# A change to a kernel

A Trainium2 kernel in raw Bass. Each change is traced through the code before it is run; then its result is given, and at the end why.

## The inputs

The reference program's inputs, by name, type and shape:

~~~text
L0_attn_x: float32 [4, 1024, 256]
L0_attn_Wq: float32 [256, 256]
L0_attn_Wk: float32 [256, 64]
L0_attn_Wv: float32 [256, 64]
L0_attn_Wo: float32 [256, 256]
L0_ffn_router_weight: float32 [16, 256]
L0_ffn_router_bias: float32 [16]
L0_ffn_w_gate: float32 [16, 128, 256]
L0_ffn_w_up: float32 [16, 128, 256]
L0_ffn_w_down: float32 [16, 256, 128]
~~~

## The kernel

This version passes the check below. Parts that the changes do not touch are left out, as marked.

~~~python
from contextlib import ExitStack
import concourse.bass as bass
from concourse import mybir
F32 = mybir.dt.float32
F32R = mybir.dt.float32r
BF16 = mybir.dt.bfloat16
ALU = mybir.AluOpType
ACT = mybir.ActivationFunctionType
AX_X = mybir.AxisListType.X
P = 128
BANK = 512
LN_EPS = 1e-5
ROUTED_SCALE = 2.5
NEG_INF = -1.0e9
Q_PARTS = (0, 0, 1, 1, 0, 2)
K_PARTS = (0, 1, 0, 1, 2, 0)
def build_layer(nc, x, wq, wk, wv, wo, wr, bias, wg, wu, wd, out):
    NB, SEQ, D = x.shape
    T = NB * SEQ
    NT = T // P
    KC = D // P
    KV = wk.shape[1]
    HD = 16
    NH = D // HD
    NG = KV // HD
    REP = NH // NG
    E, _, I = wg.shape
    EG, PG = 4, E // 4
    NBLK = T // BANK
    TB = BANK // P
    SCALE = float(HD) ** -0.5
    NPART = len(Q_PARTS)
    KROWS = NPART * HD
    NGRP = NB * NG
    KT = SEQ // P
    QB = SEQ // BANK
    STEPS = QB * KT
    UNITS = STEPS * REP
    PAIRS = REP * KT
    MX_STEPS = 13
    RING = 3
    WA = D + 2 * KV + E
    VR = KV + E
    WE = KC * I * 2 + D
    x_t = x.rearrange("b s d -> (b s) d").rearrange("(t p) d -> p t d", p=P)
    out_t = out.rearrange("b s d -> (b s) d").rearrange("(t p) d -> p t d", p=P)
    q_parts = nc.dram_tensor("q_parts", [3, NB * D, SEQ], BF16, kind="Internal").ap()
    k_parts = nc.dram_tensor("k_parts", [3, NB * KV, SEQ], BF16, kind="Internal").ap()
    attn_num = nc.dram_tensor("attn_num", [NB * D, SEQ], F32, kind="Internal").ap()
    attn_sum = nc.dram_tensor("attn_sum", [NB * D, SEQ], F32, kind="Internal").ap()
    with ExitStack() as ctx:
        def sb(name, shape, dt, scope=ctx):
            return scope.enter_context(nc.sbuf_tensor(name, shape, dt))
        def sem(name):
            return ctx.enter_context(nc.semaphore(name))
        psum = ctx.enter_context(nc.psum_tensor("psum", [P, 8 * BANK], F32))
        banks = [psum[:, BANK * i:BANK * (i + 1)] for i in range(8)]
        X = sb("X", [P, NT, D], F32)
# ... lines 59 to 67 left out
        earlier = sb("earlier", [P, EG, EG], F32)
# ... lines 69 to 72 left out
        sa = ExitStack()
# ... lines 74 to 76 left out
        wo_sb = sb("wo_sb", [P, KC, D], F32, sa)
        xn = sb("xn", [P, TB, D], F32, sa)
        stats = sb("stats", [P, NT, 6], F32, sa)
        mv = sb("mv", [P, NT, 2], F32, sa)
        var_eps = sb("var_eps", [P, NT], F32, sa)
        std = sb("std", [P, NT], F32, sa)
        rstd0 = sb("rstd0", [P, NT], F32, sa)
        newton = sb("newton", [P, NT], F32, sa)
        rstd = sb("rstd", [P, NT], F32, sa)
        part = [[sb(f"part{i}_{j}", [P, BANK], BF16, sa) for j in range(3)] for i in range(3)]
        rest = [sb(f"rest_{j}", [P, BANK], F32, sa) for j in range(3)]
        sa.close()
        sc = ExitStack()
        num_sb = sb("num_sb", [P, 2, KC, BANK], F32, sc)
        den_sb = sb("den_sb", [P, 2, KC, BANK], F32, sc)
        attn = sb("attn", [P, KC, BANK], F32, sc)
        attn_hi = sb("attn_hi", [P, KC, BANK], F32R, sc)
        attn_lo = sb("attn_lo", [P, KC, BANK], F32R, sc)
        sc.close()
        sa2 = ExitStack()
        hold = sb("hold", [P, 8200], F32, sa2)
        bb = ExitStack()
        QS = [sb("QS0", [P, REP, SEQ], BF16, bb)]
        KS = [sb(f"KS{p}", [P, SEQ], BF16, bb) for p in range(RING)]
        V = [sb(f"V{p}", [P, KT, 2 * HD], F32, bb) for p in range(RING)]
# ... lines 102 to 106 left out
        O_sb = sb("O_sb", [P, QB, BANK], F32, bb)
# ... lines 108 to 130 left out
        w_loaded = sem("w_loaded")
        consts = sem("consts")
        wa_hi_done, wa_lo_done = sem("wa_hi_done"), sem("wa_lo_done")
        ln_step = sem("ln_step")
        ve_done, std_done, xn_done = sem("ve_done"), sem("std_done"), sem("xn_done")
        tp_done, hi_done, lo_done = sem("tp_done"), sem("hi_done"), sem("lo_done")
        qk_done, vr_done, vr_read = sem("qk_done"), sem("vr_done"), sem("vr_read")
        p1_done, rest_done, p2_done, p3_done = sem("p1_done"), sem("rest_done"), sem("p2_done"), sem("p3_done")
        parts_stored = sem("parts_stored")
# ... lines 140 to 146 left out
        o_done, o_stored = sem("o_done"), sem("o_stored")
        scores_done, route = sem("scores_done"), sem("route")
        attn_loaded = [sem("attn_loaded0"), sem("attn_loaded1")]
        rden_done, attn_done, ahi_done, alo_done = sem("rden_done"), sem("attn_done"), sem("ahi_done"), sem("alo_done")
        y_done, acc_done = sem("y_done"), sem("acc_done")
        we_loaded = [sem("we_loaded0"), sem("we_loaded1")]
        whi_done, wlo_done = sem("whi_done"), sem("wlo_done")
# ... lines 154 to 158 left out
        O0 = 1
        def ring_before(u):
            if u >= 3:
                return u - 2
            return max(v for v in range(UNITS) if v % 3 == u) + 1 - UNITS
        def mx_pairs(step):
            s0, s1 = min(step, MX_STEPS), min(step + 1, MX_STEPS)
            return range(PAIRS * s0 // MX_STEPS, PAIRS * s1 // MX_STEPS)
        def turn(k):
            return k + (k + 1) // 2 if isinstance(k, int) and k < 2 * NBLK else k + NBLK
        def three(pe, psum, lhs, rhs):
            terms = [(l, r) for (lh, ll), (rh, rl) in zip(lhs, rhs) for l, r in ((lh, rh), (lh, rl), (ll, rh))]
            for i, (l, r) in enumerate(terms):
                last = pe.matmul(psum, l, r, start=(i == 0), stop=(i == len(terms) - 1))
            return last
        block = ctx.enter_context(nc.Block())
        @block.sync
        def _(sp):
            for c in range(NBLK):
                sp.dma_start(X[:, TB * c:TB * (c + 1), :], x_t[:, TB * c:TB * (c + 1), :]).then_inc(x_loaded[c], 16)
            for n in range(NBLK):
                for j in range(3):
                    M = P if j < 2 else KV
                    dst, row = (q_parts, D * (n // 2) + P * j) if j < 2 else (k_parts, KV * (n // 2))
                    for i in range(3):
                        sp.wait_ge((p1_done, p2_done, p3_done)[i], 3 * n + j + 1)
                        sp.dma_start(dst[i, row:row + M, BANK * (n % 2):BANK * (n % 2 + 1)],
                                     part[i][j][0:M, :]).then_inc(parts_stored, 16)
            def load_stacks(m, p):
                for s, (i, j) in enumerate(zip(Q_PARTS, K_PARTS)):
                    sp.dma_start(QS[p][HD * s:HD * (s + 1), :, :],
                                 q_parts[i, bass.ds(m * (REP * HD), REP * HD), :].rearrange("(h d) t -> d h t", d=HD)
                                 ).then_inc(stacks_loaded[p], 16)
                    sp.dma_start(KS[p][HD * s:HD * (s + 1), :],
                                 k_parts[j, bass.ds(m * HD, HD), :]).then_inc(stacks_loaded[p], 16)
            def load_v(m, p):
                sp.dma_start(V[p][:, :, 0:HD], V_all[:, bass.ds(m, 1), :, :].rearrange("p m t d -> p (m t) d")
                             ).then_inc(v_loaded[p], 16)
            def negmax(m, p):
                sp.wait_ge(mrows_done, m + 1)
                sp.dma_start(QS[p][KROWS:KROWS + 3, :, :].rearrange("a h (t q) -> a (h t) q", q=P),
                             mrows[:, :]).then_inc(negmax_loaded, 16)
            def next_loads(n, p):
                sp.wait_ge(st_done, UNITS * n + UNITS)
                sp.wait_ge(parts_stored, 16 * 9 * NBLK)
                load_stacks(n + RING, p)
                sp.wait_ge(pv_done, STEPS * n + STEPS + PV0)
                sp.wait_ge(vr_read, 2 * NBLK)
                load_v(n + RING, p)
            sp.wait_ge(parts_stored, 16 * 9 * NBLK)
            sp.wait_ge(vr_read, 2 * NBLK)
            for p in range(RING):
                load_stacks(p, p)
                load_v(p, p)
            negmax(0, 0)
            with sp.Fori(0, NGRP // RING - 1) as i:
                for p in range(RING):
# ... lines 216 to 219 left out
                if n + RING < NGRP:
                    next_loads(n, n % RING)
            num_v = attn_num.rearrange("(b k p) t -> b p k t", p=P, k=KC)
            den_v = attn_sum.rearrange("(b k p) t -> b p k t", p=P, k=KC)
            def load_attn(n):
                b, cols = n // 2, slice(BANK * (n % 2), BANK * (n % 2 + 1))
                sp.wait_ge(o_stored, 16 * 2 * REP * NG * (b + 1))
                sp.dma_start(num_sb[:, n % 2, :, :], num_v[b, :, :, cols]).then_inc(attn_loaded[n % 2], 16)
                sp.dma_start(den_sb[:, n % 2, :, :], den_v[b, :, :, cols]).then_inc(attn_loaded[n % 2], 16)
            def load_expert(e, p):
                w = w_raw[p]
                sp.dma_start(w[:, 0:KC * I].rearrange("p (k i) -> p k i", k=KC),
                             wg[bass.ds(e, 1), :, :].rearrange("e (k p) i -> p (e k) i", p=P)).then_inc(we_loaded[p], 16)
                sp.dma_start(w[:, KC * I:2 * KC * I].rearrange("p (k i) -> p k i", k=KC),
                             wu[bass.ds(e, 1), :, :].rearrange("e (k p) i -> p (e k) i", p=P)).then_inc(we_loaded[p], 16)
                sp.dma_start(w[:, 2 * KC * I:WE],
                             wd[bass.ds(e, 1), :, :].rearrange("e i d -> i (e d)")).then_inc(we_loaded[p], 16)
            load_attn(0)
            load_attn(1)
            load_expert(0, 0)
            load_expert(1, 1)
            def refill(e, p):
                sp.wait_ge(whi_done, e - 1)
                sp.wait_ge(wlo_done, e - 1)
                load_expert(e, p)
            for n in range(2, NBLK):
                sp.wait_ge(attn_done, n - 1)
                load_attn(n)
                if n <= 3:
                    refill(n, n - 2)
            with sp.Fori(2, E // 2) as i:
                for p in range(2):
                    refill(2 * i + p, p)
            for n in range(NBLK):
                sp.wait_ge(acc_done, TB * (turn((E - 1) * NBLK + n) + 1))
                sp.dma_start(out_t[:, TB * n:TB * (n + 1), :], X[:, TB * n:TB * (n + 1), :]).then_inc(stored, 16)
            sp.wait_ge(stored, 16 * NBLK)
        @block.gpsimd
        def _(pool):
            pool.memset(ident[:, :], 0.0).then_inc(consts, 1)
            pool.memset(earlier[:, :, :], 1.0).then_inc(consts, 1)
            for p in range(RING):
                pool.memset(V[p][:, :, HD:2 * HD], 1.0).then_inc(v_loaded[p], 16)
            pool.wait_ge(consts, 2)
            pool.affine_select(out=ident[:, :], in_=ident[:, :], compare_op=ALU.not_equal, fill=1.0, base=0,
                               pattern=[[-1, P]], channel_multiplier=1).then_inc(consts, 1)
            pool.affine_select(out=earlier[:, :, :], in_=earlier[:, :, :], compare_op=ALU.is_gt, fill=0.0, base=0,
                               pattern=[[1, EG], [-1, EG]], channel_multiplier=0).then_inc(consts, 1)
            for n in range(NBLK):
                for j in range(3):
                    M = P if j < 2 else KV
                    u = 3 * n + j
                    if n >= 1:
                        pool.wait_ge(parts_stored, 16 * 9 * n)
                    pool.wait_ge(p2_done, u + 1)
                    pool.wait_ge(rest_done, u + 1)
                    pool.tensor_tensor(part[2][j][0:M, :], rest[j][0:M, :], part[1][j][0:M, :],
                                       ALU.subtract).then_inc(p3_done, 1)
            with pool.Fori(0, NGRP) as n:
                pool.wait_ge(o_done, 2 * n + 2 + O0)
                for r in range(REP):
                    for dst, at in ((attn_num, 2 * HD * r), (attn_sum, 2 * HD * r + HD)):
                        pool.dma_start(dst[bass.ds(n * (REP * HD) + r * HD, HD), :],
                                       O_sb[at:at + HD, :, :]).then_inc(o_stored, 16)
            for n in range(NBLK):
                pool.wait_ge(attn_loaded[n % 2], 32 * (n // 2 + 1))
                pool.wait_ge(rden_done, n + 1)
                if n >= 1:
                    pool.wait_ge(ahi_done, n)
                    pool.wait_ge(alo_done, n)
                pool.tensor_tensor(attn[:, :, :], num_sb[:, n % 2, :, :], den_sb[:, n % 2, :, :], ALU.mult).then_inc(attn_done, 1)
        @block.scalar
        def _(act):
            act.dma_start(wa[:, :, 0:D], wq.rearrange("(k p) n -> p k n", p=P)).then_inc(w_loaded, 16)
            act.dma_start(wa[:, :, D:D + KV], wk.rearrange("(k p) n -> p k n", p=P)).then_inc(w_loaded, 16)
            act.dma_start(wa[:, :, D + KV:D + 2 * KV], wv.rearrange("(k p) n -> p k n", p=P)).then_inc(w_loaded, 16)
            act.dma_start(wa[:, :, D + 2 * KV:WA], wr.rearrange("(k p) n -> p k n", p=P)).then_inc(w_loaded, 16)
            act.dma_start(wo_sb[:, :, :], wo.rearrange("(k p) n -> p k n", p=P)).then_inc(w_loaded, 16)
            act.dma_start(bias_sb[:, :], bias.rearrange("(a n) -> a n", a=1).broadcast_to([P, E])).then_inc(w_loaded, 16)
            def root(c):
                act.wait_ge(ve_done, c + 1)
                act.activation(std[:, TB * c:TB * (c + 1)], var_eps[:, TB * c:TB * (c + 1)], ACT.Sqrt).then_inc(std_done, 1)
            root(0)
            act.wait_ge(w_loaded, 96)
            act.activation(wa_hi[:, :, :], wa[:, :, :], ACT.Copy).then_inc(wa_hi_done, 1)
            act.activation(wo_hi[:, :, :], wo_sb[:, :, :], ACT.Copy).then_inc(wa_hi_done, 1)
            for c in range(NBLK):
                if c + 1 < NBLK:
                    root(c + 1)
                for q in range(2 * c, 2 * c + 2):
                    act.wait_ge(tp_done, q + 1)
                    act.activation(xT_hi[:, :, 2 * P * q:2 * P * (q + 1)],
                                   banks[q % 2].rearrange("p (k t) -> p k t", k=KC), ACT.Copy).then_inc(hi_done, 1)
                for j in range(3):
                    M = P if j < 2 else KV
                    u = 3 * c + j
                    if c >= 1:
                        act.wait_ge(parts_stored, 16 * 9 * c)
                    act.wait_ge(qk_done, u + 1)
                    act.activation(part[0][j][0:M, :], banks[2 + j][0:M, :], ACT.Copy).then_inc(p1_done, 1)
                    act.wait_ge(rest_done, u + 1)
                    act.activation(part[1][j][0:M, :], rest[j][0:M, :], ACT.Copy).then_inc(p2_done, 1)
                act.wait_ge(vr_done, c + 1)
                vr = banks[5 + c % 2][:, 0:TB * VR].rearrange("p (t n) -> p t n", t=TB)
                act.activation(V_all[:, NG * (c // 2):NG * (c // 2 + 1), TB * (c % 2):TB * (c % 2 + 1), :].rearrange("p g t d -> p t g d"),
                               vr[:, :, 0:KV].rearrange("p t (g d) -> p t g d", d=HD), ACT.Copy).then_inc(vr_read, 1)
                act.activation(logits[:, TB * c:TB * (c + 1), :], vr[:, :, KV:VR], ACT.Copy).then_inc(vr_read, 1)
            act.wait_ge(vr_read, 2 * NBLK)
            act.activation(scores[:, :, :], logits[:, :, :], ACT.Sigmoid).then_inc(scores_done, 1)
            def exps(n):
                for s in range(STEPS):
                    for r in range(REP):
                        u = REP * s + r
                        if r == 0:
                            act.wait_ge(pv_done, STEPS * n + s - 1 + PV0)
                        act.wait_ge(st_done, UNITS * n + u + 1)
                        act.activation(probs[s % 2][:, r, :], banks[u % 3][:, :], ACT.Exp, scale=SCALE).then_inc(exp_done, 1)
            with act.Fori(0, NGRP) as n:
                exps(n)
            def hi_of_attn(n):
                act.wait_ge(attn_done, n + 1)
                if n >= 1:
                    act.wait_ge(y_done, 2 * turn(2 * n - 2) + 4)
                act.activation(attn_hi[:, :, :], attn[:, :, :], ACT.Copy).then_inc(ahi_done, 1)
            def w_split(p, loads):
                act.wait_ge(we_loaded[p], loads)
                act.activation(w_hi[p][:, :], w_raw[p][:, :], ACT.Copy).then_inc(whi_done, 1)
            def silu(k, par, first=False):
                act.wait_ge(g_done, k + 1)
                if not first:
                    act.wait_ge(h_done, k - 1)
                act.activation(act_g[par][:, :], banks[par][:, :], ACT.Silu).then_inc(silu_done, 1)
            def hi_of_h(k, par, first=False):
                act.wait_ge(h_done, k + 1)
                if not first:
                    act.wait_ge(y_done, 2 * turn(k - 2) + 2)
                act.activation(h_hi[par][:, :], h[par][:, :], ACT.Copy).then_inc(hhi_done, 1)
# ... lines 357 to 360 left out
            def expert_pair(i, last=False, first=False):
                for p in range(2):
                    for j in range(NBLK):
                        k = 2 * NBLK * i + NBLK * p + j
                        final = last and p == 1
                        if j == 1 and not final:
                            act.wait_ge(y_done, 2 * turn(max(k - 2, 0) if first else k - 2) + 2)
                            w_split(1 - p, 48 * i + 48 * p + 48)
                        if not (final and j == NBLK - 1):
                            silu(k + 1, (j + 1) % 2, first and k == 0)
                            hi_of_h(k + 1, (j + 1) % 2, first and k == 0)
                        if first and j % 2 == 0:
                            hi_of_attn(k // 2)
# ... lines 374 to 378 left out
        def _(dve):
            dve.memset(KS[0][KROWS:P, :], 1.0).then_inc(exp_done, EXP0)
            dve.memset(KS[1][KROWS:P, :], 1.0).then_inc(pv_done, PV0)
            dve.memset(KS[2][KROWS:P, :], 1.0).then_inc(o_done, O0)
            step = [0]
            def link(ins, s=ln_step):
                ins.then_inc(s, 1)
                step[0] += 1
                dve.wait_ge(s, step[0])
            def ln_stats(c):
                tiles = range(TB * c, TB * (c + 1))
                sl = slice(TB * c, TB * (c + 1))
                dve.wait_ge(x_loaded[c], 16)
                for t in tiles:
                    last = dve.bn_stats(stats[:, t, :], X[:, t, :])
                link(last)
                for t in tiles:
                    last = dve.bn_aggr(mv[:, t, :], stats[:, t, :])
                link(last)
                dve.tensor_scalar(var_eps[:, sl], mv[:, sl, 1], LN_EPS, None, ALU.add).then_inc(ve_done, 1)
            def ln_apply(c):
                sl = slice(TB * c, TB * (c + 1))
                dve.wait_ge(std_done, c + 1)
                dve.wait_ge(ve_done, c + 1)
                link(dve.reciprocal(rstd0[:, sl], std[:, sl]))
                link(dve.tensor_tensor(newton[:, sl], rstd0[:, sl], rstd0[:, sl], ALU.mult))
                link(dve.tensor_tensor(newton[:, sl], newton[:, sl], var_eps[:, sl], ALU.mult))
                link(dve.tensor_scalar(newton[:, sl], newton[:, sl], -0.5, 1.5, ALU.mult, ALU.add))
                link(dve.tensor_tensor(rstd[:, sl], rstd0[:, sl], newton[:, sl], ALU.mult))
                for i in range(TB):
                    t = TB * c + i
                    if c >= 1:
                        dve.wait_ge(tp_done, 2 * (c - 1) + i // 2 + 1)
                    dve.tensor_scalar(xn[:, i, :], X[:, t, :], mv[:, t, 0:1], rstd[:, t:t + 1],
                                      ALU.subtract, ALU.mult).then_inc(xn_done, 1)
            ln_stats(0)
            dve.wait_ge(consts, 4)
            dve.tensor_copy(ident_bf[:, :], ident[:, :]).then_inc(consts, 1)
            ln_stats(1)
            ln_apply(0)
            dve.wait_ge(wa_hi_done, 2)
            dve.tensor_tensor(wa_lo[:, :, :], wa[:, :, :], wa_hi[:, :, :].bitcast(F32), ALU.subtract).then_inc(wa_lo_done, 1)
            dve.tensor_tensor(wo_lo[:, :, :], wo_sb[:, :, :], wo_hi[:, :, :].bitcast(F32), ALU.subtract).then_inc(wa_lo_done, 1)
            for c in range(NBLK):
                for q in range(2 * c, 2 * c + 2):
                    dve.wait_ge(hi_done, q + 1)
                    cols = slice(2 * P * q, 2 * P * (q + 1))
                    dve.tensor_tensor(xT_lo[:, :, cols], banks[q % 2].rearrange("p (k t) -> p k t", k=KC),
                                      xT_hi[:, :, cols].bitcast(F32), ALU.subtract).then_inc(lo_done, 1)
                if c + 2 < NBLK:
                    ln_stats(c + 2)
                if c + 1 < NBLK:
                    ln_apply(c + 1)
                for j in range(3):
                    M = P if j < 2 else KV
                    u = 3 * c + j
# ... lines 435 to 437 left out
                    dve.tensor_tensor(rest[j][0:M, :], banks[2 + j][0:M, :], part[0][j][0:M, :],
                                      ALU.subtract).then_inc(rest_done, 1)
            def maxima(m, between=None):
                for v in range(PAIRS):
                    dve.wait_ge(mx_done, PAIRS * m + v + 1)
                    at = BANK * (3 + 2 * (v % 2))
                    dve.tensor_reduce(qmax[:, v:v + 1], psum[:, at:at + 2 * BANK], AX_X, ALU.max).then_inc(mx_read, 1)
                    if between is not None and v == mx_pairs(KT)[-1]:
                        output(between, 0)
                dve.wait_ge(mx_read, PAIRS * m + PAIRS)
                dve.tensor_scalar(mparts[:, 0, :], qmax[:, :], -1.0, None, ALU.mult).then_inc(chain, 1)
                dve.wait_ge(chain, 3 * m + 1)
                dve.scalar_tensor_tensor(out=mrest[:, :], in0=qmax[:, :], scalar=-1.0, in1=mparts[:, 0, :],
                                         op0=ALU.mult, op1=ALU.subtract).then_inc(chain, 1)
                dve.wait_ge(chain, 3 * m + 2)
                dve.tensor_copy(mparts[:, 1, :], mrest[:, :]).then_inc(chain, 1)
                dve.wait_ge(chain, 3 * m + 3)
                dve.tensor_tensor(mparts[:, 2, :], mrest[:, :], mparts[:, 1, :], ALU.subtract).then_inc(mparts_done, 1)
                dve.wait_ge(mT_done, m + 1)
                dve.wait_ge(negmax_loaded, 16 * m)
                dve.tensor_copy(mrows[:, :], banks[3][0:3 * PAIRS, 0:P // 2].bitcast(BF16)).then_inc(mrows_done, 1)
            def output(n, qb):
                dve.wait_ge(pv_done, STEPS * n + KT * (qb + 1) + PV0)
                dve.wait_ge(o_stored, 16 * 2 * REP * n)
                dve.tensor_copy(O_sb[:, qb, :], banks[7]).then_inc(o_done, 1)
# ... lines 463 to 526 left out
            r_(dve.tensor_scalar(cnt[:, 2, :], cnt[:, 2, :], ROUTED_SCALE, None, ALU.mult))
            r_(dve.tensor_tensor(combine[:, :, :], above, cnt[:, 2, :].unsqueeze(2).broadcast_to([P, NT, E]), ALU.mult))
            output(NGRP - 1, 0)
            output(NGRP - 1, 1)
            def inverse(n):
                dve.wait_ge(attn_loaded[n % 2], 32 * (n // 2 + 1))
                dve.reciprocal(den_sb[:, n % 2, :, :], den_sb[:, n % 2, :, :]).then_inc(rden_done, 1)
            def lo_of_attn(n):
                dve.wait_ge(ahi_done, n + 1)
                if n >= 1:
                    dve.wait_ge(y_done, 2 * turn(2 * n - 2) + 4)
                dve.tensor_tensor(attn_lo[:, :, :], attn[:, :, :], attn_hi[:, :, :].bitcast(F32), ALU.subtract).then_inc(alo_done, 1)
            def y(turns, t):
                return banks[4 + 2 * (turns % 2) + t // 2][:, D * (t % 2):D * (t % 2 + 1)]
            added = {}
            def add_attn(n):
                r = turn(2 * n) + 1
                for t in range(TB):
                    dve.wait_ge(y_done, 2 * r + t // 2 + 1)
                    if n in added:
                        dve.wait_ge(acc_done, TB * added[n] + t + 1)
                    xt = X[:, TB * n + t, :]
                    dve.tensor_tensor(xt, y(r, t), xt, ALU.add).then_inc(acc_done, 1)
                added[n] = r
            def w_split(p, count):
                dve.wait_ge(whi_done, count)
                dve.tensor_tensor(w_lo[p][:, :], w_raw[p][:, :], w_hi[p][:, :].bitcast(F32), ALU.subtract).then_inc(wlo_done, 1)
            def gated(k, par, first=False):
                dve.wait_ge(u_done, k + 1)
                dve.wait_ge(silu_done, k + 1)
                if not first:
                    dve.wait_ge(hhi_done, k - 1)
                    dve.wait_ge(hlo_done, k - 1)
                dve.tensor_tensor(h[par][:, :], banks[2 + par][:, :], act_g[par][:, :], ALU.mult).then_inc(h_done, 1)
                dve.wait_ge(hhi_done, k + 1)
                dve.tensor_tensor(h_lo[par][:, :], h[par][:, :], h_hi[par][:, :].bitcast(F32), ALU.subtract).then_inc(hlo_done, 1)
            def add_expert(k, j, e):
                r = turn(k)
                for t in range(TB):
                    dve.wait_ge(y_done, 2 * r + t // 2 + 1)
                    if not isinstance(k, int):
                        dve.wait_ge(acc_done, TB * r + t - TB)
                    elif j in added:
                        dve.wait_ge(acc_done, TB * added[j] + t + 1)
                    tile = TB * j + t
                    dve.scalar_tensor_tensor(out=X[:, tile, :], in0=y(r if isinstance(r, int) else j, t),
                                             scalar=combine[:, tile, bass.ds(e, 1)], in1=X[:, tile, :],
                                             op0=ALU.mult, op1=ALU.add).then_inc(acc_done, 1)
                if isinstance(r, int):
                    added[j] = r
            inverse(0)
            w_split(0, 1)
            gated(0, 0, True)
            def expert_pair(i, last=False, first=False):
                for p in range(2):
                    for j in range(NBLK):
                        k = 2 * NBLK * i + NBLK * p + j
                        final = last and p == 1
                        if j == 1 and not final:
                            w_split(1 - p, 2 * i + p + 2)
                        if not (final and j == NBLK - 1):
                            gated(k + 1, (j + 1) % 2, first and k == 0)
                        if first and j % 2 == 0:
                            lo_of_attn(k // 2)
                        if first and j % 2 == 1 and k // 2 + 1 < NBLK:
                            inverse(k // 2 + 1)
                        add_expert(k, j, 2 * i + p)
                        if first and j % 2 == 0:
                            add_attn(k // 2)
            expert_pair(0, first=True)
            added.clear()
            with dve.Fori(1, E // 2 - 1) as i:
                expert_pair(i)
# ... lines 600 to 603 left out
        def _(pe):
            def transposes(c):
                for q in range(2 * c, 2 * c + 2):
                    if q >= 2:
                        pe.wait_ge(lo_done, q - 1)
                    for t in range(2):
                        pe.wait_ge(xn_done, 2 * q + t + 1)
                        for k in range(KC):
                            at = 2 * P * k + P * t
                            last = pe.transpose(banks[q % 2][:, at:at + P], xn[:, (2 * q + t) % TB, P * k:P * (k + 1)], ident[:, :])
                    last.then_inc(tp_done, 1)
            def xT(k, sl):
                return xT_hi[:, k, sl], xT_lo[:, k, sl]
            def project(c):
                sl = slice(BANK * c, BANK * (c + 1))
                pe.wait_ge(lo_done, 2 * c + 2)
                if c == 0:
                    pe.wait_ge(wa_lo_done, 2)
                for j in range(3):
                    if c >= 1:
                        pe.wait_ge(rest_done, 3 * (c - 1) + j + 1)
                    M = P if j < 2 else KV
                    lhs = [(wa_hi[:, k, P * j:P * j + M], wa_lo[:, k, P * j:P * j + M]) for k in range(KC)]
                    three(pe, banks[2 + j][0:M, :], lhs, [xT(k, sl) for k in range(KC)]).then_inc(qk_done, 1)
                if c >= 2:
                    pe.wait_ge(vr_read, 2 * (c - 1))
                for t in range(TB):
                    at = BANK * c + P * t
                    rhs = [(wa_hi[:, k, D + KV:WA], wa_lo[:, k, D + KV:WA]) for k in range(KC)]
                    last = three(pe, banks[5 + c % 2][:, VR * t:VR * (t + 1)], [xT(k, slice(at, at + P)) for k in range(KC)], rhs)
                last.then_inc(vr_done, 1)
# ... lines 635 to 637 left out
                project(c)
                if c + 1 < NBLK:
                    transposes(c + 1)
            def max_pair(m, p, v):
                head, qt = v // KT, v % KT
                if not isinstance(m, int) or m > 0 or v >= 2:
                    pe.wait_ge(mx_read, PAIRS * m + v - 1)
                    if v == 0:
                        pe.wait_ge(mrows_done, m)
                for half in range(2):
                    last = pe.matmul(banks[3 + 2 * (v % 2) + half], QS[p][0:KROWS, head, P * qt:P * (qt + 1)],
                                     KS[p][0:KROWS, BANK * half:BANK * (half + 1)], start=True, stop=True)
                last.then_inc(mx_done, 1)
            def turn_maxima(m):
                pe.wait_ge(mparts_done, m + 1)
                pe.transpose(banks[3][0:3 * PAIRS, 0:P // 2].bitcast(BF16),
                             mparts[:, :, :].rearrange("p a q -> p (a q)"), ident_bf[:, :]).then_inc(mT_done, 1)
            def values(n, i, p, s):
                kt = s % KT
                pe.wait_ge(exp_done, UNITS * n + REP * (s + 1) + EXP0)
                if kt == 0:
                    pe.wait_ge(o_done, 2 * n + s // KT + O0)
                if s == 0:
                    pe.wait_ge(v_loaded[p], 16 * i + 32)
                for r in range(REP):
                    last = pe.matmul(banks[7][2 * HD * r:2 * HD * (r + 1), :], V[p][:, kt, :], probs[s % 2][:, r, :],
                                     start=(kt == 0), stop=(kt == KT - 1))
                last.then_inc(pv_done, 1)
            def attend(n, i, p, more=True):
# ... lines 667 to 670 left out
                for s in range(STEPS):
                    qb, kt = s // KT, s % KT
                    mx = list(mx_pairs(s)) if more else []
                    for r in range(REP):
                        u = REP * s + r
                        pe.wait_ge(exp_done, UNITS * n + ring_before(u) + EXP0)
                        pe.matmul(banks[u % 3], KS[p][0:KROWS + 3, P * kt:P * (kt + 1)],
                                  QS[p][0:KROWS + 3, r, BANK * qb:BANK * (qb + 1)], start=True, stop=True).then_inc(st_done, 1)
                        if mx and r >= 1:
                            max_pair(n + 1, p1, mx.pop(0))
# ... lines 681 to 683 left out
                        turn_maxima(n + 1)
                values(n, i, p, STEPS - 1)
            pe.wait_ge(stacks_loaded[0], 16 * 2 * NPART)
            for v in range(PAIRS):
                max_pair(0, 0, v)
            turn_maxima(0)
            with pe.Fori(0, NGRP // RING) as i:
# ... lines 691 to 693 left out
            def project_attn(n):
                pe.wait_ge(alo_done, n + 1)
                r = turn(2 * n) + 1
                for t in range(TB):
                    if r >= 2 and t % 2 == 0:
                        pe.wait_ge(acc_done, TB * (r - 2) + t + 2)
                    lhs = [(attn_hi[:, k, P * t:P * (t + 1)], attn_lo[:, k, P * t:P * (t + 1)]) for k in range(KC)]
                    rhs = [(wo_hi[:, k, :], wo_lo[:, k, :]) for k in range(KC)]
                    last = three(pe, banks[4 + 2 * (r % 2) + t // 2][:, D * (t % 2):D * (t % 2 + 1)], lhs, rhs)
                    if t % 2:
                        last.then_inc(y_done, 1)
            def gate_up(k, blk, p, par, first=False):
                sl = slice(BANK * blk, BANK * (blk + 1))
                rhs = [xT(c, sl) for c in range(KC)]
                for m, (read, done) in enumerate(((silu_done, g_done), (h_done, u_done))):
                    if not first:
                        pe.wait_ge(read, k - 1)
                    at = KC * I * m
                    lhs = [(w_hi[p][:, at + I * c:at + I * (c + 1)], w_lo[p][:, at + I * c:at + I * (c + 1)]) for c in range(KC)]
                    three(pe, banks[2 * m + par][:, :], lhs, rhs).then_inc(done, 1)
# ... lines 714 to 729 left out
            def expert_pair(i, last=False, first=False):
                for p in range(2):
                    for j in range(NBLK):
                        k = 2 * NBLK * i + NBLK * p + j
                        final = last and p == 1
                        if not (final and j == NBLK - 1):
                            if j == NBLK - 1:
                                pe.wait_ge(wlo_done, 2 * i + p + 2)
                                gate_up(k + 1, 0, 1 - p, 0)
                            else:
                                gate_up(k + 1, j + 1, p, (j + 1) % 2, first and k == 0)
                        down(k, j, p)
                        if first and j % 2 == 0:
                            project_attn(k // 2)
# ... lines 744 to 747 left out
def kernel(L0_attn_x, L0_attn_Wq, L0_attn_Wk, L0_attn_Wv, L0_attn_Wo, L0_ffn_router_weight, L0_ffn_router_bias,
           L0_ffn_w_gate, L0_ffn_w_up, L0_ffn_w_down):
    import numpy as np
    import concourse.bacc as bacc
    from concourse.bass_utils import run_bass_kernel_spmd
    arrays = {
        "x_in": L0_attn_x, "wq_in": L0_attn_Wq, "wk_in": L0_attn_Wk, "wv_in": L0_attn_Wv, "wo_in": L0_attn_Wo,
        "wr_in": np.transpose(L0_ffn_router_weight), "bias_in": L0_ffn_router_bias,
        "wg_in": np.transpose(L0_ffn_w_gate, (0, 2, 1)), "wu_in": np.transpose(L0_ffn_w_up, (0, 2, 1)),
        "wd_in": np.transpose(L0_ffn_w_down, (0, 2, 1)),
# ... lines 758 to 760 left out
    ins = [nc.dram_tensor(name, a.shape, mybir.dt.from_np(a.dtype), kind="ExternalInput").ap() for name, a in arrays.items()]
    out = nc.dram_tensor("out", arrays["x_in"].shape, F32, kind="ExternalOutput").ap()
# ... lines 763 to 766 left out
~~~

## The check

Each version is built for the chip and then run in the instruction-level simulator with its race detector on. The run must end, and the outputs must be finite and agree with the reference within bounds. A version can fail by a data race, a semaphore race, a deadlock, NaN or inf, wrong values, a read of memory that it has not written, or a refusal by the build. The simulator fills memory that was never written with NaN and refuses most reads of bytes that still belong to an earlier tile.

## Change 1, to the kernel above

~~~diff
--- before.py
+++ after.py
@@ -47,7 +47,8 @@
     q_parts = nc.dram_tensor("q_parts", [3, NB * D, SEQ], BF16, kind="Internal").ap()
     k_parts = nc.dram_tensor("k_parts", [3, NB * KV, SEQ], BF16, kind="Internal").ap()
     attn_num = nc.dram_tensor("attn_num", [NB * D, SEQ], F32, kind="Internal").ap()
-    attn_sum = nc.dram_tensor("attn_sum", [NB * D, SEQ], F32, kind="Internal").ap()
+    attn_sum = nc.dram_tensor("attn_sum", [NB * NH, SEQ], F32, kind="Internal").ap()
+    attn_inv = nc.dram_tensor("attn_inv", [NB * P, SEQ], F32, kind="Internal").ap()
     with ExitStack() as ctx:
         def sb(name, shape, dt, scope=ctx):
             return scope.enter_context(nc.sbuf_tensor(name, shape, dt))
@@ -83,18 +84,21 @@
         rstd0 = sb("rstd0", [P, NT], F32, sa)
         newton = sb("newton", [P, NT], F32, sa)
         rstd = sb("rstd", [P, NT], F32, sa)
+        shift = sb("shift", [P, NT], F32, sa)
         part = [[sb(f"part{i}_{j}", [P, BANK], BF16, sa) for j in range(3)] for i in range(3)]
         rest = [sb(f"rest_{j}", [P, BANK], F32, sa) for j in range(3)]
         sa.close()
         sc = ExitStack()
         num_sb = sb("num_sb", [P, 2, KC, BANK], F32, sc)
-        den_sb = sb("den_sb", [P, 2, KC, BANK], F32, sc)
+        inv_sb = sb("inv_sb", [P, 2, BANK], F32, sc)
+        sums = sb("sums", [P, NB, SEQ * NH // P], F32, sc)
+        inv = sb("inv", [P, NB, SEQ * NH // P], F32, sc)
         attn = sb("attn", [P, KC, BANK], F32, sc)
         attn_hi = sb("attn_hi", [P, KC, BANK], F32R, sc)
         attn_lo = sb("attn_lo", [P, KC, BANK], F32R, sc)
         sc.close()
         sa2 = ExitStack()
-        hold = sb("hold", [P, 8200], F32, sa2)
+        hold = sb("hold", [P, 8240], F32, sa2)
         bb = ExitStack()
         QS = [sb("QS0", [P, REP, SEQ], BF16, bb)]
         KS = [sb(f"KS{p}", [P, SEQ], BF16, bb) for p in range(RING)]
@@ -132,7 +136,7 @@
         consts = sem("consts")
         wa_hi_done, wa_lo_done = sem("wa_hi_done"), sem("wa_lo_done")
         ln_step = sem("ln_step")
-        ve_done, std_done, xn_done = sem("ve_done"), sem("std_done"), sem("xn_done")
+        ve_done, std_done, rstd_done, xn_done = sem("ve_done"), sem("std_done"), sem("rstd_done"), sem("xn_done")
         tp_done, hi_done, lo_done = sem("tp_done"), sem("hi_done"), sem("lo_done")
         qk_done, vr_done, vr_read = sem("qk_done"), sem("vr_done"), sem("vr_read")
         p1_done, rest_done, p2_done, p3_done = sem("p1_done"), sem("rest_done"), sem("p2_done"), sem("p3_done")
@@ -147,7 +151,8 @@
         o_done, o_stored = sem("o_done"), sem("o_stored")
         scores_done, route = sem("scores_done"), sem("route")
         attn_loaded = [sem("attn_loaded0"), sem("attn_loaded1")]
-        rden_done, attn_done, ahi_done, alo_done = sem("rden_done"), sem("attn_done"), sem("ahi_done"), sem("alo_done")
+        sums_loaded, inv_done, inv_stored = sem("sums_loaded"), sem("inv_done"), sem("inv_stored")
+        attn_done, ahi_done, alo_done = sem("attn_done"), sem("ahi_done"), sem("alo_done")
         y_done, acc_done = sem("y_done"), sem("acc_done")
         we_loaded = [sem("we_loaded0"), sem("we_loaded1")]
         whi_done, wlo_done = sem("whi_done"), sem("wlo_done")
@@ -176,7 +181,7 @@
         def _(sp):
             for c in range(NBLK):
                 sp.dma_start(X[:, TB * c:TB * (c + 1), :], x_t[:, TB * c:TB * (c + 1), :]).then_inc(x_loaded[c], 16)
-            for n in range(NBLK):
+            def store_parts(n):
                 for j in range(3):
                     M = P if j < 2 else KV
                     dst, row = (q_parts, D * (n // 2) + P * j) if j < 2 else (k_parts, KV * (n // 2))
@@ -205,11 +210,16 @@
                 sp.wait_ge(pv_done, STEPS * n + STEPS + PV0)
                 sp.wait_ge(vr_read, 2 * NBLK)
                 load_v(n + RING, p)
-            sp.wait_ge(parts_stored, 16 * 9 * NBLK)
-            sp.wait_ge(vr_read, 2 * NBLK)
-            for p in range(RING):
-                load_stacks(p, p)
-                load_v(p, p)
+            for n in range(NBLK):
+                store_parts(n)
+                if n == 1:
+                    sp.wait_ge(parts_stored, 16 * 9 * 2)
+                    for p in range(RING):
+                        load_stacks(p, p)
+                if n == 2:
+                    sp.wait_ge(vr_read, 2 * 2)
+                    for p in range(RING):
+                        load_v(p, p)
             negmax(0, 0)
             with sp.Fori(0, NGRP // RING - 1) as i:
                 for p in range(RING):
@@ -220,12 +230,21 @@
                 if n + RING < NGRP:
                     next_loads(n, n % RING)
             num_v = attn_num.rearrange("(b k p) t -> b p k t", p=P, k=KC)
-            den_v = attn_sum.rearrange("(b k p) t -> b p k t", p=P, k=KC)
+            inv_v = attn_inv.rearrange("(b p) t -> b p t", p=P)
+            sum_c = attn_sum.rearrange("(b h) (s c) -> (h s) b c", b=NB, c=P)
+            inv_c = attn_inv.rearrange("(b d h) (s c) -> b (h s) d c", b=NB, h=NH, c=P)
+            def load_sums(b0, b1):
+                sp.wait_ge(o_stored, 16 * 2 * REP * NG * b1)
+                sp.dma_start(sums[:, b0:b1, :], sum_c[:, b0:b1, :]).then_inc(sums_loaded, 16)
+            def store_inverses(b0, b1, count):
+                sp.wait_ge(inv_done, count)
+                for b in range(b0, b1):
+                    sp.dma_start(inv_c[b], inv[:, b, :].unsqueeze(1).broadcast_to([P, HD // KC, P])).then_inc(inv_stored, 16)
+                sp.wait_ge(inv_stored, 16 * b1)
             def load_attn(n):
                 b, cols = n // 2, slice(BANK * (n % 2), BANK * (n % 2 + 1))
-                sp.wait_ge(o_stored, 16 * 2 * REP * NG * (b + 1))
                 sp.dma_start(num_sb[:, n % 2, :, :], num_v[b, :, :, cols]).then_inc(attn_loaded[n % 2], 16)
-                sp.dma_start(den_sb[:, n % 2, :, :], den_v[b, :, :, cols]).then_inc(attn_loaded[n % 2], 16)
+                sp.dma_start(inv_sb[:, n % 2, :], inv_v[b, :, cols]).then_inc(attn_loaded[n % 2], 16)
             def load_expert(e, p):
                 w = w_raw[p]
                 sp.dma_start(w[:, 0:KC * I].rearrange("p (k i) -> p k i", k=KC),
@@ -234,10 +253,13 @@
                              wu[bass.ds(e, 1), :, :].rearrange("e (k p) i -> p (e k) i", p=P)).then_inc(we_loaded[p], 16)
                 sp.dma_start(w[:, 2 * KC * I:WE],
                              wd[bass.ds(e, 1), :, :].rearrange("e i d -> i (e d)")).then_inc(we_loaded[p], 16)
+            load_expert(0, 0)
+            load_expert(1, 1)
+            load_sums(0, NB - 1)
+            store_inverses(0, NB - 1, 1)
             load_attn(0)
             load_attn(1)
-            load_expert(0, 0)
-            load_expert(1, 1)
+            load_sums(NB - 1, NB)
             def refill(e, p):
                 sp.wait_ge(whi_done, e - 1)
                 sp.wait_ge(wlo_done, e - 1)
@@ -247,6 +269,8 @@
                 load_attn(n)
                 if n <= 3:
                     refill(n, n - 2)
+                if n == 3:
+                    store_inverses(NB - 1, NB, 2)
             with sp.Fori(2, E // 2) as i:
                 for p in range(2):
                     refill(2 * i + p, p)
@@ -275,49 +299,67 @@
                     pool.wait_ge(rest_done, u + 1)
                     pool.tensor_tensor(part[2][j][0:M, :], rest[j][0:M, :], part[1][j][0:M, :],
                                        ALU.subtract).then_inc(p3_done, 1)
-            with pool.Fori(0, NGRP) as n:
-                pool.wait_ge(o_done, 2 * n + 2 + O0)
-                for r in range(REP):
-                    for dst, at in ((attn_num, 2 * HD * r), (attn_sum, 2 * HD * r + HD)):
-                        pool.dma_start(dst[bass.ds(n * (REP * HD) + r * HD, HD), :],
+            num_h = attn_num.rearrange("(b d h) t -> b h d t", b=NB, h=NH)
+            with pool.Fori(0, NB) as b:
+                for g in range(NG):
+                    n = b * NG + g
+                    pool.wait_ge(o_done, 2 * n + 2 + O0)
+                    for r in range(REP):
+                        at = 2 * HD * r
+                        pool.dma_start(num_h[bass.ds(b, 1), REP * g + r, :, :].rearrange("a d t -> (a d) t"),
                                        O_sb[at:at + HD, :, :]).then_inc(o_stored, 16)
+                        pool.dma_start(attn_sum[bass.ds(n * REP + r, 1), :],
+                                       O_sb[at + HD:at + HD + 1, :, :]).then_inc(o_stored, 16)
             for n in range(NBLK):
                 pool.wait_ge(attn_loaded[n % 2], 32 * (n // 2 + 1))
-                pool.wait_ge(rden_done, n + 1)
                 if n >= 1:
                     pool.wait_ge(ahi_done, n)
                     pool.wait_ge(alo_done, n)
-                pool.tensor_tensor(attn[:, :, :], num_sb[:, n % 2, :, :], den_sb[:, n % 2, :, :], ALU.mult).then_inc(attn_done, 1)
+                pool.tensor_tensor(attn[:, :, :], num_sb[:, n % 2, :, :],
+                                   inv_sb[:, n % 2, :].unsqueeze(1).broadcast_to([P, KC, BANK]), ALU.mult).then_inc(attn_done, 1)
         @block.scalar
         def _(act):
             act.dma_start(wa[:, :, 0:D], wq.rearrange("(k p) n -> p k n", p=P)).then_inc(w_loaded, 16)
             act.dma_start(wa[:, :, D:D + KV], wk.rearrange("(k p) n -> p k n", p=P)).then_inc(w_loaded, 16)
             act.dma_start(wa[:, :, D + KV:D + 2 * KV], wv.rearrange("(k p) n -> p k n", p=P)).then_inc(w_loaded, 16)
             act.dma_start(wa[:, :, D + 2 * KV:WA], wr.rearrange("(k p) n -> p k n", p=P)).then_inc(w_loaded, 16)
-            act.dma_start(wo_sb[:, :, :], wo.rearrange("(k p) n -> p k n", p=P)).then_inc(w_loaded, 16)
+            act.dma_start(wo_sb[:, :, :], wo.rearrange("d h n -> (d h) n").rearrange("(k p) n -> p k n", p=P)).then_inc(w_loaded, 16)
             act.dma_start(bias_sb[:, :], bias.rearrange("(a n) -> a n", a=1).broadcast_to([P, E])).then_inc(w_loaded, 16)
             def root(c):
                 act.wait_ge(ve_done, c + 1)
                 act.activation(std[:, TB * c:TB * (c + 1)], var_eps[:, TB * c:TB * (c + 1)], ACT.Sqrt).then_inc(std_done, 1)
+            def normalise(c):
+                act.wait_ge(rstd_done, c + 1)
+                for i in range(TB):
+                    t = TB * c + i
+                    if c >= 1:
+                        act.wait_ge(tp_done, 2 * (c - 1) + i // 2 + 1)
+                    act.activation(xn[:, i, :], X[:, t, :], ACT.Identity, bias=shift[:, t:t + 1],
+                                   scale=rstd[:, t:t + 1]).then_inc(xn_done, 1)
             root(0)
+            root(1)
+            normalise(0)
             act.wait_ge(w_loaded, 96)
             act.activation(wa_hi[:, :, :], wa[:, :, :], ACT.Copy).then_inc(wa_hi_done, 1)
             act.activation(wo_hi[:, :, :], wo_sb[:, :, :], ACT.Copy).then_inc(wa_hi_done, 1)
             for c in range(NBLK):
-                if c + 1 < NBLK:
-                    root(c + 1)
                 for q in range(2 * c, 2 * c + 2):
                     act.wait_ge(tp_done, q + 1)
                     act.activation(xT_hi[:, :, 2 * P * q:2 * P * (q + 1)],
                                    banks[q % 2].rearrange("p (k t) -> p k t", k=KC), ACT.Copy).then_inc(hi_done, 1)
+                if c + 1 < NBLK:
+                    normalise(c + 1)
+                if c + 2 < NBLK:
+                    root(c + 2)
+                if c >= 1:
+                    act.wait_ge(parts_stored, 16 * 9 * c)
                 for j in range(3):
                     M = P if j < 2 else KV
-                    u = 3 * c + j
-                    if c >= 1:
-                        act.wait_ge(parts_stored, 16 * 9 * c)
-                    act.wait_ge(qk_done, u + 1)
+                    act.wait_ge(qk_done, 3 * c + j + 1)
                     act.activation(part[0][j][0:M, :], banks[2 + j][0:M, :], ACT.Copy).then_inc(p1_done, 1)
-                    act.wait_ge(rest_done, u + 1)
+                for j in range(3):
+                    M = P if j < 2 else KV
+                    act.wait_ge(rest_done, 3 * c + j + 1)
                     act.activation(part[1][j][0:M, :], rest[j][0:M, :], ACT.Copy).then_inc(p2_done, 1)
                 act.wait_ge(vr_done, c + 1)
                 vr = banks[5 + c % 2][:, 0:TB * VR].rearrange("p (t n) -> p t n", t=TB)
@@ -396,7 +438,7 @@
                     last = dve.bn_aggr(mv[:, t, :], stats[:, t, :])
                 link(last)
                 dve.tensor_scalar(var_eps[:, sl], mv[:, sl, 1], LN_EPS, None, ALU.add).then_inc(ve_done, 1)
-            def ln_apply(c):
+            def ln_scale(c):
                 sl = slice(TB * c, TB * (c + 1))
                 dve.wait_ge(std_done, c + 1)
                 dve.wait_ge(ve_done, c + 1)
@@ -405,17 +447,13 @@
                 link(dve.tensor_tensor(newton[:, sl], newton[:, sl], var_eps[:, sl], ALU.mult))
                 link(dve.tensor_scalar(newton[:, sl], newton[:, sl], -0.5, 1.5, ALU.mult, ALU.add))
                 link(dve.tensor_tensor(rstd[:, sl], rstd0[:, sl], newton[:, sl], ALU.mult))
-                for i in range(TB):
-                    t = TB * c + i
-                    if c >= 1:
-                        dve.wait_ge(tp_done, 2 * (c - 1) + i // 2 + 1)
-                    dve.tensor_scalar(xn[:, i, :], X[:, t, :], mv[:, t, 0:1], rstd[:, t:t + 1],
-                                      ALU.subtract, ALU.mult).then_inc(xn_done, 1)
+                dve.scalar_tensor_tensor(out=shift[:, sl], in0=mv[:, sl, 0], scalar=-1.0, in1=rstd[:, sl],
+                                         op0=ALU.mult, op1=ALU.mult).then_inc(rstd_done, 1)
             ln_stats(0)
             dve.wait_ge(consts, 4)
             dve.tensor_copy(ident_bf[:, :], ident[:, :]).then_inc(consts, 1)
             ln_stats(1)
-            ln_apply(0)
+            ln_scale(0)
             dve.wait_ge(wa_hi_done, 2)
             dve.tensor_tensor(wa_lo[:, :, :], wa[:, :, :], wa_hi[:, :, :].bitcast(F32), ALU.subtract).then_inc(wa_lo_done, 1)
             dve.tensor_tensor(wo_lo[:, :, :], wo_sb[:, :, :], wo_hi[:, :, :].bitcast(F32), ALU.subtract).then_inc(wa_lo_done, 1)
@@ -425,10 +463,10 @@
                     cols = slice(2 * P * q, 2 * P * (q + 1))
                     dve.tensor_tensor(xT_lo[:, :, cols], banks[q % 2].rearrange("p (k t) -> p k t", k=KC),
                                       xT_hi[:, :, cols].bitcast(F32), ALU.subtract).then_inc(lo_done, 1)
+                if c + 1 < NBLK:
+                    ln_scale(c + 1)
                 if c + 2 < NBLK:
                     ln_stats(c + 2)
-                if c + 1 < NBLK:
-                    ln_apply(c + 1)
                 for j in range(3):
                     M = P if j < 2 else KV
                     u = 3 * c + j
@@ -527,10 +565,11 @@
             r_(dve.tensor_scalar(cnt[:, 2, :], cnt[:, 2, :], ROUTED_SCALE, None, ALU.mult))
             r_(dve.tensor_tensor(combine[:, :, :], above, cnt[:, 2, :].unsqueeze(2).broadcast_to([P, NT, E]), ALU.mult))
             output(NGRP - 1, 0)
+            def inverses(b0, b1, count):
+                dve.wait_ge(sums_loaded, 16 * count)
+                dve.reciprocal(inv[:, b0:b1, :], sums[:, b0:b1, :]).then_inc(inv_done, 1)
+            inverses(0, NB - 1, 1)
             output(NGRP - 1, 1)
-            def inverse(n):
-                dve.wait_ge(attn_loaded[n % 2], 32 * (n // 2 + 1))
-                dve.reciprocal(den_sb[:, n % 2, :, :], den_sb[:, n % 2, :, :]).then_inc(rden_done, 1)
             def lo_of_attn(n):
                 dve.wait_ge(ahi_done, n + 1)
                 if n >= 1:
@@ -574,7 +613,6 @@
                                              op0=ALU.mult, op1=ALU.add).then_inc(acc_done, 1)
                 if isinstance(r, int):
                     added[j] = r
-            inverse(0)
             w_split(0, 1)
             gated(0, 0, True)
             def expert_pair(i, last=False, first=False):
@@ -588,11 +626,11 @@
                             gated(k + 1, (j + 1) % 2, first and k == 0)
                         if first and j % 2 == 0:
                             lo_of_attn(k // 2)
-                        if first and j % 2 == 1 and k // 2 + 1 < NBLK:
-                            inverse(k // 2 + 1)
                         add_expert(k, j, 2 * i + p)
                         if first and j % 2 == 0:
                             add_attn(k // 2)
+                        if first and k == 3:
+                            inverses(NB - 1, NB, 2)
             expert_pair(0, first=True)
             added.clear()
             with dve.Fori(1, E // 2 - 1) as i:
@@ -625,6 +663,7 @@
                     M = P if j < 2 else KV
                     lhs = [(wa_hi[:, k, P * j:P * j + M], wa_lo[:, k, P * j:P * j + M]) for k in range(KC)]
                     three(pe, banks[2 + j][0:M, :], lhs, [xT(k, sl) for k in range(KC)]).then_inc(qk_done, 1)
+            def project_by_token(c):
                 if c >= 2:
                     pe.wait_ge(vr_read, 2 * (c - 1))
                 for t in range(TB):
@@ -638,6 +677,7 @@
                 project(c)
                 if c + 1 < NBLK:
                     transposes(c + 1)
+                project_by_token(c)
             def max_pair(m, p, v):
                 head, qt = v // KT, v % KT
                 if not isinstance(m, int) or m > 0 or v >= 2:
@@ -684,6 +724,8 @@
                         turn_maxima(n + 1)
                 values(n, i, p, STEPS - 1)
             pe.wait_ge(stacks_loaded[0], 16 * 2 * NPART)
+            pe.wait_ge(rest_done, 3 * NBLK)
+            pe.wait_ge(vr_read, 2 * NBLK)
             for v in range(PAIRS):
                 max_pair(0, 0, v)
             turn_maxima(0)
@@ -751,7 +793,7 @@
     import concourse.bacc as bacc
     from concourse.bass_utils import run_bass_kernel_spmd
     arrays = {
-        "x_in": L0_attn_x, "wq_in": L0_attn_Wq, "wk_in": L0_attn_Wk, "wv_in": L0_attn_Wv, "wo_in": L0_attn_Wo,
+        "x_in": L0_attn_x, "wq_in": L0_attn_Wq, "wk_in": L0_attn_Wk, "wv_in": L0_attn_Wv, "wo_in": np.transpose(np.reshape(L0_attn_Wo, (16, 16, 256)), (1, 0, 2)),
         "wr_in": np.transpose(L0_ffn_router_weight), "bias_in": L0_ffn_router_bias,
         "wg_in": np.transpose(L0_ffn_w_gate, (0, 2, 1)), "wu_in": np.transpose(L0_ffn_w_up, (0, 2, 1)),
         "wd_in": np.transpose(L0_ffn_w_down, (0, 2, 1)),
~~~

### Trace

1. Hunks in order.
 - `attn_sum` shrinks to `[NB * NH, SEQ]`; `attn_inv [NB * P, SEQ]` is new in DRAM.
 - `shift` joins scope `sa`; `den_sb` gives way to `inv_sb`, `sums`, `inv` in `sc`; `hold` goes 8200 to 8240.
 - Semaphores `rstd_done`, `sums_loaded`, `inv_done`, `inv_stored` arrive; `rden_done` leaves.
 - sync: stacks and V of the first three groups load inside the store loop.
 - sync: expert loads come before sums; inverses go through DRAM; `load_attn` loses its `o_stored` wait.
 - gpsimd: numerators stored in (d h) row order, one sum row per head; the multiply broadcasts `inv_sb`.
 - scalar: `normalise` writes `xn`; all p1 copies precede the p2 copies.
 - vector: `ln_scale` writes `shift`; `inverses` replaces `inverse`.
 - tensor: `project_by_token` follows the next transposes; two waits precede `max_pair`.
 - host: `wo_in` is permuted.

2. Sizes. Four 32-row head slots fill bank 7, so REP=4. Two 512-column halves give SEQ=1024; D=256, NH=16, NG=4. The guard `n <= 3` on `refill` suggests NBLK above 4. Group tails after `NGRP // RING` suggest NGRP is no multiple of 3. NB=4, NBLK=8, NGRP=16, NT=32 fits; NB=2 would make `load_attn(2)` precede the last inverse store, but then `n <= 3` would be idle. NB=4 is taken, as an inference.

3. Scope overlay. `sa` grows by 32 floats and `hold` by 40. Any fit inside 8200 stays inside 8240. `sc` holds 2048+1024+512+512+3072=7168 floats, under `hold`. Growth after `hold` is 160 bytes; the SBUF total cannot be formed from the printed lines.

4. Does LayerNorm deadlock? Scalar runs `root(0)`, `root(1)`, `normalise(0)`; vector runs `ln_stats(0)`, `ln_stats(1)`, `ln_scale(0)`. `root(1)` needs `ve_done` 2, which is issued before `ln_scale(0)` waits for `std_done` 1. Trip c=0: vector's `ln_scale(1)` needs `std_done` 2, already queued; `normalise(1)` needs `rstd_done` 2; then `root(2)` needs `ve_done` 3 from `ln_stats(2)`, which follows `ln_scale(1)`. Trip c=6: `ln_scale(7)` needs `root(7)`, queued in trip 5. No cycle.

5. Who orders `shift` and `rstd` for ScalarE? `link(...)` waits for `rstd` before the `scalar_tensor_tensor` that increments `rstd_done`. Each column slice is written once. `X` is loaded before the stats that lead to `rstd_done`. Scale and bias are `[P, 1]` operands, which the Trainium skill's ScalarE page allows; x*rstd - mean*rstd is the former value up to rounding. `xn[:, i, :]` is overwritten only after `tp_done` 2(c-1)+i//2+1, the transposes of the two tiles involved.

6. Tensor order. `transposes(c+1)` needs `xn_done` from `normalise(c+1)`, whose waits are `tp_done` up to 2c+2 and `rstd_done`, both independent of `project_by_token(c)`. Then `vr_done` is incremented; scalar waits for it after p2. For c>=2 the token banks wait for `vr_read` 2(c-1). Closed.

7. Could the regrouped p1 copies collide in PSUM? Scalar may read bank 3 while vector reads bank 2 for `rest[0]`: different banks. The rest of block c needs p1 of the same j, because it reads `part[0][j]`; the lines of its waits are left out. p1 for c waits for 144c on `parts_stored`, so old `part[0]` and `part[1]` bytes are stored.

8. Early loads. At n==1 exactly 18 stores exist and the wait is 288, the full count, so partial DMA increments cannot fake it. Groups 0 to 2 are in batch 0, whose rows come from blocks 0 and 1. `load_v` waits for `vr_read` 4, two per block from one engine, covering blocks 0 and 1. `KS` rows 96 up are the memset's and rows 0 to 95 the DMA's. Could `QS` overlay live LayerNorm bytes? `QS0`, `KS` and `V` lie after `hold`. The lines placing `QS[1]` and `QS[2]` are left out. `hold` itself likely does not house them. Later groups wait for 144*NBLK and `vr_read` 2*NBLK in `next_loads`.

9. Does the tensor engine start `max_pair` too soon? The old load order implied finished banks. Now `rest_done` 24 covers banks 0 to 4, as vector does `lo_done` first, and `vr_read` 16 covers banks 5 and 6. Closed by those two waits.

10. Store layout. Head 4g+r of batch b writes `num_h` rows d*16+h, matching `wo_in` as (d, h, n). The view `(a d) t` has a size-1 axis of stride 16 rows-of-16, so it merges. `attn_sum` row n*REP+r is b*16+head. `o_stored` still gains 8 DMAs per group, so `output` counts stand.

11. Inverse layout. `sum_c` partitions are (h s): strides 1024 and 128, one uniform step of 128. `inv_c[b]` is [128, 8, 128], and the source broadcast is [P, HD // KC = 8, P]; each destination element is named once. Row b*128+d*16+h is partition p with p%16=h, and `num_sb` partition p of either k has row k*128+p, also h=p%16. The broadcast over KC is correct.

12. First sums. `load_sums(0, 3)` needs 16*2*4*4*3=1536. Could group 12's increments fake that? `output(12, ...)` itself waits for 1536 before O_sb is rewritten, so pool cannot issue them earlier. Vector's `inverses(0, 3, 1)` waits for 16; sync reaches that load after the last `negmax`, whose maxima precede it on vector. No cycle with `output(15, 1)`. `inv_stored` 48 is three full DMAs.

13. Last sums. They wait for 2048, needing `output(15, 1)`, which follows the first inverse. `load_attn(2)` and (3) are batch 1. At n==3 sync waits for `inv_done` 2, given by vector at k==3. Reaching k==3 needs attention blocks 0 and 1 and experts 0 and 1, all loaded; `refill(3, 1)` needs `whi_done` and `wlo_done` 2, reached at k=1. Blocks 4 and 5 read batch 2, already stored; block 6 reads batch 3 after `inv_stored` 64. The removed `o_stored` wait in `load_attn` is covered by 1536 and 2048.

14. Expert loads moved. Formerly two `load_attn` calls preceded them, waiting only for 512, batch 0. Sync's passage through `next_loads` (`pv_done` of late groups) already lies beyond that. Where `w_raw` sits is in left-out lines, but no needed order is visibly lost.

15. `rden_done` removal: pool reads `inv_sb` after `attn_loaded` 32*(n//2+1), which counts both DMAs of that slot; `attn_done` n-1 guards reuse. Pool's operands are SBUF only. Closed.

16. No printed line yields a fault. The riskiest access is the `attn_inv` read in `load_attn(6)`, closed by `sp.wait_ge(inv_stored, 16 * b1)` at n==3. Left over are the inferred NB and the unseen placements. The forecast is that the version should pass.

Verdict before the run: it passes the check (chance of passing: 84 in 100).

### Result

The version passed the check.

## Why change 1 passed

A near version failed with a data race:

~~~text
PsumBankConflict: PSUM bank conflict (core 0): PE WRITE(psum) and the earlier Activation READ(psum) both use PSUM bank 3, partitions 0-31, and nothing orders them: the earlier instruction is Activation instruction #122 and engine PE is only synchronized with Activation instructions through #120.
Prior Instruction I-1174 : ACT Activation wait:S[qk_done]>=23 out=[dt.bfloat16@part0_1_set:[[512, 128], [1, 512]]] in=[dt.float32@psum_set+1536:[[4096, 128], [1, 512]], 0, 1, 0] func=ActivationFunctionType.Copy  update:S[p1_done]++1
[cut]
~~~

From that version to this one:

~~~diff
--- before.py
+++ after.py
@@ -725,4 +725,6 @@
                 values(n, i, p, STEPS - 1)
             pe.wait_ge(stacks_loaded[0], 16 * 2 * NPART)
+            pe.wait_ge(rest_done, 3 * NBLK)
+            pe.wait_ge(vr_read, 2 * NBLK)
             for v in range(PAIRS):
                 max_pair(0, 0, v)
~~~

The riskiest spot is the first `max_pair(0, 0, v)` loop, which writes banks 3 to 6. Before this change the wait on `stacks_loaded[0]` protected them: `load_stacks` followed `sp.wait_ge(parts_stored, 16 * 9 * NBLK)` and `sp.wait_ge(vr_read, 2 * NBLK)`, so every projection had been copied out of its bank. The loads now start at `n == 1` after 288, which covers blocks 0 and 1 only, so that wait no longer speaks for later blocks.

The added `pe.wait_ge(rest_done, 3 * NBLK)` and `pe.wait_ge(vr_read, 2 * NBLK)` take its place. `rest[j]` subtracts `part[0][j]`, which ScalarE's copy produces, so `rest_done` stands for both engines' reads of banks 2 to 4, given the vector wait in left-out lines. `vr_read` covers banks 5 and 6.

The near version differs by these two lines only. Its message names the read: `qk_done>=23` is 3·7+1+1, block 7, j=1, bank 3 (offset 1536 = 3·512), and the PE is synchronised only through #120 while the reader is #122. It prints the PE side only as a write to bank 3; `max_pair(0, 0, 0)` is the likely instruction.

The rule comes from the message and the Trainium skill's PSUM page: two engines must not access one bank and quadrant unordered; on the chip, accesses that fall at the same time raise an error, and the colliding read mostly gets wrong data. No chip run is shown.

The trace in hindsight. Step 9 decided it: it saw that the old load order had implied finished banks and closed the gap with the two added waits, 24 and 16. It leaves ScalarE's own reads of banks 2 to 4 to step 7, where the vector waits are left out.



Step 2 inferred NB=4 and NBLK=8; the message's `qk_done>=23` fits block 7 as the last. Steps 3, 8 and 14 rested on left-out lines: the SBUF total and where `QS[1]`, `QS[2]` and `w_raw` lie. The pass settles the placements for the simulator only. Step 16 named the `attn_inv` read as riskiest; the near run shows the bank handover as one that does break.

To carry over. When a load is moved earlier, list what its old waits also implied for later users of other memory; here a stack load that had waited for all parts also guarded PSUM banks, and the consumer then needs its own waits on the banks' readers.
